# Transformer layer with rotary causal linear attention and ternary gated feed-forward

A Trainium2 kernel in raw Bass, and a series of changes to it. Each change is traced through the code, then its result is given.

The kernel processes a sequence of 1024 rows in eight chunks of 128. For each chunk it projects and rotates queries and keys, applies causal linear attention with a running `state`, projects the result, adds the residual and normalises it; a gated feed-forward with ternary weights then runs in two halves of 512 rows. Each engine has its own hand-written instruction stream: the PE does matmuls and transposes into PSUM, the scalar engine does activations and high-part copies, the vector engine does elementwise work and low parts, Pool helps with SBUF work, and the sync engine issues loads. Chunks 1 to 6 run in a loop of three trips with two chunks each, while the first and last chunks are unrolled around it. Order between engines comes only from semaphores: a `Stage` turns a chunk or half base and an index into the count that a reader awaits, and `ends` raises that count when the producing instruction completes.

## The inputs

The reference program's inputs, by name, type and shape:

~~~text
L0_attn_x: float32 [1, 1024, 256]
L0_attn_Wq: float32 [2048, 256]
L0_attn_Wk: float32 [512, 256]
L0_attn_Wv: float32 [512, 256]
L0_attn_Wo: float32 [256, 2048]
L0_ffn_w1: float32 [682, 256]
L0_ffn_w3: float32 [682, 256]
L0_ffn_w2: float32 [256, 682]
~~~

## The kernel

This version passes the check below. Parts that the changes do not touch are left out, as marked.

~~~python
from contextlib import ExitStack
import numpy as np
import concourse.bass as bass
from concourse import mybir
P = 128
F32 = mybir.dt.float32
F32R = mybir.dt.float32r
ALU = mybir.AluOpType
ACT = mybir.ActivationFunctionType
S, DM = 1024, 256
HEADS, KV_HEADS, HD = 16, 4, 128
REP = HEADS // KV_HEADS
HIDDEN = int(2 * DM * 4 / 3)
ROPE_BASE = 10000.0
DEN_EPS = 1e-6
LN_EPS = 1e-5
CHUNKS = S // P
KT = DM // P
GROUPS = KV_HEADS
GW = REP * HD
VW = HD + 1
VS = HD + 2
HALF = HD // 2
HALVES = 2
HALF_S = S // HALVES
TILES = HALF_S // P
HC = -(-HIDDEN // P)
HW = HIDDEN // HC + 1
HID = [min(HW, HIDDEN - j * HW) for j in range(HC)]
ROPE_W = HALF + HD
PIECE = KT * GW
LOOP = 4
FFN_LOOP = 12
class Stage:
    def __init__(self, sem, per, whole):
        self.sem, self.step, self.whole = sem, whole // per, whole
    def done(self, base, k=0):
        return base + self.whole + (k + 1) * self.step
    def part_done(self, base, k, part):
        return base + self.whole + k * self.step + (part + 1) * (self.step // 2)
def build(nc, x_seq, x_t, wq_t, wk_t, wv_t, wo_t, w1_t, w3_t, w2_t, tables, out):
    with ExitStack() as ctx:
        def sb(name, shape, dt=F32):
            return ctx.enter_context(nc.sbuf_tensor(name, shape, dt))
        def sem(name):
            return ctx.enter_context(nc.semaphore(name))
        def stage(name, per=1, whole=LOOP):
            return Stage(sem(name), per, whole)
# ... lines 49 to 119 left out
        ps = ctx.enter_context(nc.psum_tensor("ps", [P, 8, 512], F32))
# ... lines 121 to 207 left out
        def start_at_one_round(eng, *stages):
            for st in stages:
                eng.sem_inc(st.sem, st.whole)
        def skip_first_chunk(eng, *stages):
            start_at_one_round(eng, *stages)
        def ends(inst, st, parts=1):
            inst.then_inc(st.sem, st.step // parts)
        def before(c, g):
            return (c, g - 1) if g else (c - LOOP, GROUPS - 1)
        UNITS = ["k", 0, "v", 1, 2, 3]
        IN_SLOT = [["k", 0], ["v", 1], [2], [3]]
        ROTATED_IN_SLOT = [["k", 0], [1], [2], [3]]
        PRODUCTS = {"k": 0, 0: 1, 1: 0, 2: 1, 3: 0}
# ... lines 221 to 227 left out
        NW, NU = len(srcs), len(UNITS)
        BY_POOL = [4, 8, 9]
        BY_DVE = [0, 1, 2, 3, 6, 5, 7]
        def raw_piece(i):
            return slots[i % len(slots)].rearrange("p (k n) -> p k n", k=srcs[i].shape[1])
        def split_piece(i):
            if i < NU:
                return w_hi_u[:, i], w_lo_u[:, i]
            g = i - NU
            return wo_hi[:, REP * g:REP * (g + 1), :], wo_lo[:, REP * g:REP * (g + 1), :]
        def wait_low_split(eng, i):
            if i in BY_POOL:
                eng.wait_ge(g_wlo, BY_POOL.index(i) + 1)
            else:
                eng.wait_ge(v_wlo, BY_DVE.index(i) + 1)
        def bank(u):
            return proj_ps[UNITS.index(u) % 2]
        def rows_of(c):
            return bass.ds(c * (P // LOOP), P)
        PARTS = [slice(0, HALF_S // 2), slice(HALF_S // 2, HALF_S)]
        def r2(half, s):
            b = [kf[0], kf[1], probs, attn][half // FFN_LOOP * 2 + s // 2]
            return b[:, (s % 2) * DM:(s % 2 + 1) * DM]
        block = ctx.enter_context(nc.Block())
        @block.sync
        def _(sp):
            xt_src = x_t.rearrange("(k p) s -> p k s", p=P)
            early = 2 * P + ROPE_W
            def wait_used(i):
                wait_low_split(sp, i)
                if i < NU:
                    st = {"k": p_k, "v": p_v}.get(UNITS[i], p_q)
                    sp.wait_ge(st.sem, st.done(0, 0 if st is not p_q else UNITS[i]))
            def load_piece(i):
                if i >= len(slots):
                    wait_used(i - len(slots))
                sp.dma_start(raw_piece(i), srcs[i]).then_inc(s_w[i % len(slots)], 16)
# ... lines 265 to 271 left out
            for i in range(NU, NW):
                load_piece(i)
            sp.dma_start(x_all[:, :, :], x_seq.rearrange("(c p) d -> p c d", p=P)).then_inc(s_x, 16)
            for i in range(3, len(slots)):
                wait_used(i)
            kn = "p (k n) -> p k n"
            sp.dma_start(raw1.rearrange(kn, k=KT), w1_t.rearrange("(k p) n -> p k n", p=P)).then_inc(s_w1, 16)
            sp.dma_start(raw3.rearrange(kn, k=KT), w3_t.rearrange("(k p) n -> p k n", p=P)).then_inc(s_w3, 16)
            full = (HC - 1) * HW
            sp.dma_start(raw2[0:HW, 0:(HC - 1) * DM].rearrange("p (j n) -> p j n", n=DM),
# ... lines 282 to 290 left out
        def _(pe):
# ... lines 292 to 341 left out
            def turn_k(c, par, first=False):
                pe.wait_ge(v_kf.sem, v_kf.done(c))
                pe.wait_ge(a_q.sem, a_q.done(c, 0 if first else -1))
                for g in range(GROUPS):
                    last = nc.tensor.transpose(turn_ps[:, g * P:(g + 1) * P],
                                               kf[par][:, g * HD:(g + 1) * HD], ident)
                ends(last, p_kt)
            def scores(c, g, par):
# ... lines 350 to 358 left out
                ends(last, p_sc)
            def attend(c, g, par, no_state=False, last_chunk=False):
                pe.wait_ge(v_pr.sem, v_pr.done(c, g))
                pe.wait_ge(a_v.sem, a_v.done(c))
                if not last_chunk or g == 0:
                    pe.wait_ge(v_st.sem, v_st.done(c, g - 1))
                pe.wait_ge(v_at.sem, v_at.done(c, g - 1))
                for h in range(REP):
                    o = o_ps[:, h // 2, h % 2, 0:VW]
                    last = nc.tensor.matmul(o, probs[:, h * P:(h + 1) * P], v1[par][:, g, 0:VW],
                                            start=True, stop=no_state)
                    if not no_state:
                        last = nc.tensor.matmul(o, qf[g % 2][:, h * P:(h + 1) * P], state[:, g, 0:VW],
                                                start=False, stop=True)
                if not last_chunk:
                    last = nc.tensor.matmul(upd_ps, kf[par][:, g * HD:(g + 1) * HD],
                                            v1[par][:, g, 0:VW], start=True, stop=True)
                ends(last, p_o)
            def turn_attn(c, g):
                pe.wait_ge(v_at.sem, v_at.done(c, g))
                pe.wait_ge(v_al.sem, v_al.done(c, g - 1))
                if g == (2 if c is C7 else 1):
                    pe.wait_ge(v_xl.sem, v_xl.done(c - LOOP))
                for h in range(REP):
                    last = nc.tensor.transpose(at_ps[:, h * P:(h + 1) * P],
                                               attn[:, h * HD:(h + 1) * HD], ident)
                ends(last, p_at)
            def out_project(c, g):
                pe.wait_ge(v_al.sem, v_al.done(c, g))
                if g == 0:
                    pe.wait_ge(v_y.sem, v_y.done(c, -1))
                for h in range(REP):
                    hh = g * REP + h
                    parts = [(at_lo, wo_hi), (at_hi, wo_hi), (at_hi, wo_lo)]
                    for n, (ap, wp) in enumerate(parts):
                        last = nc.tensor.matmul(y_ps, ap[:, h * P:(h + 1) * P], wp[:, hh, :],
                                                start=(hh == 0 and n == 0),
                                                stop=(hh == HEADS - 1 and n == 2))
                if g == GROUPS - 1:
                    ends(last, p_y)
            def turn_x1(c):
                pe.wait_ge(v_x1.sem, v_x1.done(c))
                if c is C7:
                    pe.wait_ge(f_g.sem, f_g.done(H0, HC - 2))
                else:
                    pe.wait_ge(v_al.sem, v_al.done(c + LOOP, 1 if c is C6 else 0))
                dst = last_x1t_ps if c is C7 else at_ps
                for k in range(KT):
                    last = nc.tensor.transpose(dst[:, k * P:(k + 1) * P],
                                               x1c[:, k * P:(k + 1) * P], ident)
                ends(last, p_x1t)
            def hidden(half, j, pair):
                at = half // FFN_LOOP * HALF_S
                n = HID[j]
                for T, dst in zip((T1, T3), h_ps[pair]):
                    for k in range(KT):
                        for m, xp in enumerate([x1t_lo, x1t_hi]):
                            last = nc.tensor.matmul(dst[0:n, :], T[:, k, j * HW:j * HW + n],
                                                    xp[:, k, at:at + HALF_S],
                                                    start=(k == 0 and m == 0), stop=(k == KT - 1 and m == 1))
                ends(last, f_h)
            def down(half, j):
                in_parts = (half, j) == (H1, HC - 1)
                if not in_parts:
                    pe.wait_ge(f_gl.sem, f_gl.done(half, j))
                n = HID[j]
                for s in range(TILES):
                    if in_parts and s % 2 == 0:
                        pe.wait_ge(f_gl.sem, f_gl.part_done(half, j, s // 2))
                    for m, gp in enumerate([g_hi, g_lo]):
                        last = nc.tensor.matmul(y2_ps[s], gp[0:n, j, s * P:(s + 1) * P], T2[0:n, j, :],
# ... lines 430 to 432 left out
                if not in_parts:
                    ends(last, f_y)
            def slot(c, g, par, first=False, x1=True, new_w=(), new_wo=()):
                turn_q(c, g + 1) if g < GROUPS - 1 else turn_q(c + LOOP, 0)
                scores(c, g, par)
                if not first:
                    turn_attn(*before(c, g))
                for i in new_w:
                    wait_low_split(pe, i)
                for u in IN_SLOT[g]:
                    project(c + LOOP, u)
                if g == 2:
                    turn_k(c + LOOP, 1 - par)
                attend(c, g, par, no_state=not x1)
                for i in new_wo:
                    wait_low_split(pe, i)
                if not first:
                    out_project(*before(c, g))
                if g == 1 and x1:
                    turn_x1(c - LOOP)
# ... lines 453 to 455 left out
            pe.wait_ge(s_const, 16)
            turn_q(0, 0, first=True)
            project_first(NU - 2)
            turn_k(0, 0, first=True)
            project_first(NU - 1)
            pe.wait_ge(s_set, 1)
            pe.wait_ge(v_kt.sem, v_kt.done(0))
            slot(0, 0, 0, first=True, x1=False, new_w=(0, 1))
            slot(0, 1, 0, x1=False, new_w=(2, 3), new_wo=(NU,))
            slot(0, 2, 0, x1=False, new_w=(4,), new_wo=(NU + 1,))
# ... lines 466 to 469 left out
            pe.wait_ge(v_pr.sem, v_pr.done(0, 3))
            nc.tensor.matmul(score_ps[:, 0:4], ones[:, :], wsum[:, :], start=True, stop=True).then_inc(p_sum, 1)
            pe.wait_ge(v_scale, 2)
            with pe.Fori(LOOP, C7 - 2 * LOOP + 1, 2 * LOOP) as c:
                for g in range(GROUPS):
                    slot(c, g, 1)
                for g in range(GROUPS):
                    slot(c + LOOP, g, 0)
            for g in range(GROUPS):
                if g < GROUPS - 1:
                    turn_q(C7, g + 1)
                scores(C7, g, 1)
                turn_attn(*before(C7, g))
                if g == 1:
                    pe.wait_ge(v_t, 2)
                    pe.wait_ge(v_qr.sem, v_qr.done(C7, 3))
                elif g:
                    pe.wait_ge(f_g.sem, f_g.done(H0, g - 2))
                if g:
                    hidden(H0, g - 1, 0)
                if g == 2:
                    turn_x1(C6)
                attend(C7, g, 1, last_chunk=True)
                out_project(*before(C7, g))
            pe.wait_ge(a_q.sem, a_q.done(C7, 3))
            pe.wait_ge(v_pr.sem, v_pr.done(C7, 3))
            hidden(H0, 3, 1)
            turn_attn(C7, GROUPS - 1)
            pe.wait_ge(f_g.sem, f_g.done(H0, 2))
            hidden(H0, 4, 0)
            out_project(C7, GROUPS - 1)
            pe.wait_ge(f_g.sem, f_g.done(H0, 3))
            hidden(H0, 5, 1)
            pe.wait_ge(v_al.sem, v_al.done(C7, 3))
            pe.wait_ge(v_at.sem, v_at.done(C7, 3))
            pe.wait_ge(v_y.sem, v_y.done(C7))
            pe.wait_ge(v_t, 4)
            for j in range(HC - 2):
                down(H0, j)
            turn_x1(C7)
            down(H0, HC - 2)
            down(H0, HC - 1)
# ... lines 512 to 526 left out
        def _(act):
            start_at_one_round(act, a_x, a_q, a_qh, a_k, a_kt, a_v, a_at, a_x1, f_th, f_gh, f_o)
            def copy(out_ap, in_ap):
                return nc.scalar.activation(out_ap, in_ap, ACT.Copy)
            def split_x(c):
                if c is not LOOP:
                    act.wait_ge(p_q.sem, p_q.done(c, -1))
                ends(copy(xc_hi[:, :, :], xt_all[:, :, rows_of(c)]), a_x)
            def split_weight(i):
                act.wait_ge(s_w[i % len(slots)], 16 * (i // len(slots) + 1))
                copy(split_piece(i)[0], raw_piece(i)).then_inc(s_whi, 1)
            def q_parts(c, g, k_follows=True):
                act.wait_ge(p_qt.sem, p_qt.done(c, g))
                if g == GROUPS - 1 and k_follows:
                    act.wait_ge(v_kf.sem, v_kf.done(c + LOOP))
                else:
                    act.wait_ge(v_qf.sem, v_qf.done(c, g - 1))
                nc.scalar.activation(q_exp[:, :], turn_ps, ACT.Exp)
                ends(nc.scalar.activation(q_relu[:, :], turn_ps, ACT.Relu), a_q)
            def q_high(c, g):
                act.wait_ge(v_qf.sem, v_qf.done(c, g))
                act.wait_ge(p_sc.sem, p_sc.done(c, g - 1))
                ends(copy(q_hi[:, :], qf[g % 2][:, :]), a_qh)
            def k_parts(c):
                act.wait_ge(g_k.sem, g_k.done(c))
                act.wait_ge(v_qf.sem, v_qf.done(c - LOOP, 2))
                nc.scalar.activation(k_exp[:, :], k_rot[:, :], ACT.Exp)
                ends(nc.scalar.activation(k_relu[:, :], k_rot[:, :], ACT.Relu), a_k)
            def copy_v(c, par):
                act.wait_ge(p_v.sem, p_v.done(c))
                act.wait_ge(p_o.sem, p_o.done(c - 2 * LOOP, GROUPS - 1))
                ends(copy(v1[par][:, :, 0:HD], bank("v").rearrange("p (g d) -> p g d", g=GROUPS)), a_v)
            def split_kt(c, par):
                act.wait_ge(p_kt.sem, p_kt.done(c))
                ends(copy(kt_hi[par][:, :], turn_ps), a_kt)
            def split_attn(c, g):
                act.wait_ge(p_at.sem, p_at.done(c, g))
                ends(copy(at_hi[:, :], at_ps), a_at)
            def split_x1(c):
                act.wait_ge(p_x1t.sem, p_x1t.done(c))
                src = last_x1t_ps if c is C7 else at_ps[:, 0:DM]
                ends(copy(x1t_hi[:, :, rows_of(c)], src.rearrange("p (k s) -> p k s", k=KT)), a_x1)
            def slot(c, g, par, first=False, x1=True, sum_weights=False):
                nxt = (c, g + 1) if g < GROUPS - 1 else (c + LOOP, 0)
                if g == 0 and not first:
                    split_x(c + LOOP)
                q_parts(*nxt)
                if not first:
                    split_attn(*before(c, g))
                if sum_weights:
                    sum_w1()
                q_high(*nxt)
                if g == 1:
                    k_parts(c + LOOP)
                    copy_v(c + LOOP, 1 - par)
                    if x1:
                        split_x1(c - LOOP)
                if g == 2:
                    split_kt(c + LOOP, 1 - par)
            def sum_w1():
                act.wait_ge(s_w1, 16)
                act.wait_ge(s_set, 2)
                for piece in (7, 8):
                    wait_low_split(act, piece)
                nc.scalar.activation(waste[:, 0:N1], raw1, ACT.Abs, accum_out=wsum[:, 0:1]).then_inc(a_abs, 1)
            def sum_w2():
                full, p, q = (HC - 1) * DM, HID[0], HID[-1]
                act.wait_ge(s_w2, 32)
                act.wait_ge(a_abs, 1)
                nc.scalar.activation(waste[0:p, 0:full], raw2[0:p, 0:full], ACT.Abs,
                                     accum_out=wsum[0:p, 2:3]).then_inc(a_abs, 1)
                act.wait_ge(a_abs, 2)
                nc.scalar.activation(waste[0:q, full:N2], raw2[0:q, full:N2], ACT.Abs,
                                     accum_out=wsum[0:q, 3:4]).then_inc(a_abs, 1)
            def tanh(half, j, pair):
                n = HID[j]
                act.wait_ge(f_h.sem, f_h.done(half, j))
                if j >= 2:
                    act.wait_ge(f_a.sem, f_a.done(half, j - 2))
                ends(nc.scalar.activation(tanh_h[j % 2][0:n, :], h_ps[pair][0][0:n, :], ACT.Tanh,
                                          scale=scale[0:n, 6:7]), f_th)
            def split_gate(half, j):
                n = HID[j]
                act.wait_ge(f_g.sem, f_g.done(half, j))
                if half == H1:
                    act.wait_ge(f_y.sem, f_y.done(H0, j))
                ends(copy(g_hi[0:n, j, :], gate[j % 2][0:n, :]), f_gh)
            def split_last_gate(part):
                n, cols = HID[-1], PARTS[part]
                act.wait_ge(f_g.sem, f_g.part_done(H1, HC - 1, part))
                act.wait_ge(f_y.sem, f_y.done(H0, HC - 1))
                ends(copy(g_hi[0:n, HC - 1, cols], gate[(HC - 1) % 2][0:n, cols]), f_gh, 2)
            def normalise(half, s):
                act.wait_ge(f_nb.sem, f_nb.done(half, 1 if half == H0 else s // 2))
                row = half // FFN_LOOP * TILES + s
                ends(nc.scalar.activation(x_all[:, row, :], r2(half, s), ACT.Identity,
                                          bias=shift2[:, s:s + 1], scale=rstd2[:, s:s + 1]), f_o)
            skip_first_chunk(act, a_x)
            for i in range(4):
                split_weight(i)
            k_parts(0)
            copy_v(0, 0)
            act.wait_ge(v_kf.sem, v_kf.done(0))
            q_parts(0, 0, k_follows=False)
            q_high(0, 0)
            split_kt(0, 0)
            act.wait_ge(s_xt, 16)
            split_x(LOOP)
            split_weight(4)
            slot(0, 0, 0, first=True, x1=False)
            for i in (5, 6):
                split_weight(i)
            slot(0, 1, 0, x1=False)
            for i in (7, 8):
                split_weight(i)
            slot(0, 2, 0, x1=False)
            split_weight(9)
            slot(0, 3, 0, x1=False, sum_weights=True)
            sum_w2()
            with act.Fori(LOOP, C7 - 2 * LOOP + 1, 2 * LOOP) as c:
                for g in range(GROUPS):
                    slot(c, g, 1)
                for g in range(GROUPS):
                    slot(c + LOOP, g, 0)
            for g in range(GROUPS):
                if g < GROUPS - 1:
                    q_parts(C7, g + 1, k_follows=False)
                split_attn(*before(C7, g))
                if g < GROUPS - 1:
                    q_high(C7, g + 1)
                if g == 1:
                    act.wait_ge(g_q.sem, g_q.done(C7, 3))
                    act.wait_ge(v_scale, 3)
                if g:
                    tanh(H0, g - 1, 0)
                if g == 2:
                    split_x1(C6)
                if g:
                    split_gate(H0, g - 1)
            tanh(H0, 3, 1)
            split_attn(C7, GROUPS - 1)
            split_gate(H0, 3)
            tanh(H0, 4, 0)
            split_gate(H0, 4)
            tanh(H0, 5, 1)
            split_gate(H0, 5)
            split_x1(C7)
            for j in range(HC - 1):
                if j <= 1:
                    act.wait_ge(f_a.sem, f_a.done(H0, HC - 2 + j))
                tanh(H1, j, j % 2)
                if j >= 1:
                    split_gate(H1, j - 1)
                if j == HC - 2:
                    normalise(H0, 0)
                    normalise(H0, 1)
            tanh(H1, HC - 1, (HC - 1) % 2)
            split_gate(H1, HC - 2)
            for part in range(2):
                split_last_gate(part)
            for s in (2, 3):
                normalise(H0, s)
            for s in (0, 1):
                normalise(H1, s)
        @block.vector
        def _(dve):
            start_at_one_round(dve, v_x, v_kr, v_qr, v_kf, v_kt, v_qf, v_pr, v_rden, v_de, v_at, v_st,
                               v_al, v_y, v_bs, v_mv, v_ve, v_x1, v_xl, f_a, f_g, f_gl, f_r, f_bs,
                               f_mv, f_ve, f_nb)
            def split_x(c):
                dve.wait_ge(a_x.sem, a_x.done(c))
                ends(nc.vector.tensor_tensor(xc_lo[:, :, :], xt_all[:, :, rows_of(c)],
                                             xc_hi[:, :, :].bitcast(F32), ALU.subtract), v_x)
            def split_weight(i):
                hi, lo = split_piece(i)
                dve.wait_ge(s_whi, i + 1)
                nc.vector.tensor_tensor(lo, raw_piece(i), hi.bitcast(F32), ALU.subtract).then_inc(v_wlo, 1)
            def rotate(c, u):
                b = PRODUCTS[u]
                if u == "k":
                    dve.wait_ge(p_k.sem, p_k.done(c))
                    dve.wait_ge(g_q.sem, g_q.done(c, -1))
                else:
                    dve.wait_ge(p_q.sem, p_q.done(c, u))
                    if u == 1:
                        dve.wait_ge(g_k.sem, g_k.done(c))
                    else:
                        dve.wait_ge(g_q.sem, g_q.done(c, u - 2))
                cos = rope[:, bass.ds(c * (ROPE_W // LOOP), HALF)]
# ... lines 716 to 721 left out
                last = nc.vector.tensor_tensor(rs[b][:, :].rearrange(halves, t=2, e=HALF),
                                               bank(u).rearrange(halves, t=2, e=HALF)[:, :, ::-1, :],
                                               sin.to_broadcast([P, REP, 2, HALF]), ALU.mult)
                ends(last, v_kr if u == "k" else v_qr)
            def make_kf(c, par):
                dve.wait_ge(a_k.sem, a_k.done(c))
                dve.wait_ge(p_o.sem, p_o.done(c - 2 * LOOP, GROUPS - 1))
                ends(nc.vector.scalar_tensor_tensor(kf[par][:, :], k_exp[:, :], 1.0, k_relu[:, :],
                                                    ALU.min, ALU.add), v_kf)
            def split_kt(c, par):
                dve.wait_ge(a_kt.sem, a_kt.done(c))
                ends(nc.vector.tensor_tensor(kt_lo[par][:, :], turn_ps, kt_hi[par][:, :].bitcast(F32),
                                             ALU.subtract), v_kt)
            def make_qf(c, g):
                dve.wait_ge(a_q.sem, a_q.done(c, g))
                dve.wait_ge(p_o.sem, p_o.done(c, g - 2))
                ends(nc.vector.scalar_tensor_tensor(qf[g % 2][:, :], q_exp[:, :], 1.0, q_relu[:, :],
                                                    ALU.min, ALU.add), v_qf)
            def mask(c, g):
                dve.wait_ge(p_sc.sem, p_sc.done(c, g))
                dve.wait_ge(p_o.sem, p_o.done(c, g - 1))
                hq = "p (h q) -> p h q"
                ends(nc.vector.tensor_tensor(probs[:, :].rearrange(hq, h=REP),
                                             score_ps.rearrange(hq, h=REP),
                                             causal.unsqueeze(1).to_broadcast([P, REP, P]),
                                             ALU.mult), v_pr)
            def normalise(c, g, last_chunk=False):
                dve.wait_ge(p_o.sem, p_o.done(c, g))
                ends(nc.vector.tensor_scalar(den[:, :].rearrange("p (b h) -> p b h", b=2),
                                             o_ps[:, :, :, HD], DEN_EPS, None, ALU.add), v_de)
                if not last_chunk:
                    ends(nc.vector.tensor_tensor(state[:, g, 0:VW], upd_ps, state[:, g, 0:VW],
                                                 ALU.add), v_st)
                dve.wait_ge(v_de.sem, v_de.done(c, g))
                ends(nc.vector.reciprocal(rden[:, :], den[:, :]), v_rden)
                dve.wait_ge(v_rden.sem, v_rden.done(c, g))
                dve.wait_ge(p_at.sem, p_at.done(c, g - 1))
                rb = rden[:, :].rearrange("p (b h) -> p b h", b=2).unsqueeze(3).to_broadcast([P, 2, 2, HD])
                ends(nc.vector.tensor_tensor(attn[:, :].rearrange("p (b h d) -> p b h d", b=2, h=2),
                                             o_ps[:, :, :, 0:HD], rb, ALU.mult), v_at)
            def split_attn(c, g):
                dve.wait_ge(a_at.sem, a_at.done(c, g))
                ends(nc.vector.tensor_tensor(at_lo[:, :], at_ps, at_hi[:, :].bitcast(F32),
                                             ALU.subtract), v_al)
            def residual(c):
                dve.wait_ge(p_y.sem, p_y.done(c))
                ends(nc.vector.tensor_tensor(res[:, :].rearrange("p (a d) -> p a d", a=1),
                                             y_ps.rearrange("p (a d) -> p a d", a=1),
                                             x_all[:, bass.ds(c // LOOP, 1), :], ALU.add), v_y)
            def row_stats(c):
                dve.wait_ge(v_y.sem, v_y.done(c))
                ends(nc.vector.bn_stats(stats[:, :], res[:, :]), v_bs)
                dve.wait_ge(v_bs.sem, v_bs.done(c))
                ends(nc.vector.bn_aggr(mv[:, :], stats[:, :]), v_mv)
                dve.wait_ge(v_mv.sem, v_mv.done(c))
                ends(nc.vector.tensor_scalar(veps[:, :], mv[:, 1:2], LN_EPS, None, ALU.add), v_ve)
            def make_x1(c):
                dve.wait_ge(g_rs.sem, g_rs.done(c))
                dve.wait_ge(p_x1t.sem, p_x1t.done(c, -1))
                dve.wait_ge(g_x1.sem, g_x1.done(c, -1))
                ends(nc.vector.tensor_scalar(x1c[:, :], res[:, :], mv[:, 0:1], rstd[:, :],
                                             ALU.subtract, ALU.mult), v_x1)
            def split_x1(c):
                dve.wait_ge(a_x1.sem, a_x1.done(c))
                src = last_x1t_ps if c is C7 else at_ps[:, 0:DM]
                ends(nc.vector.tensor_tensor(x1t_lo[:, :, rows_of(c)],
                                             src.rearrange("p (k s) -> p k s", k=KT),
                                             x1t_hi[:, :, rows_of(c)].bitcast(F32), ALU.subtract), v_xl)
            def sum_w3():
                dve.wait_ge(s_w3, 16)
                dve.wait_ge(s_set, 2)
                nc.vector.tensor_reduce(wsum[:, 1:2], raw3, mybir.AxisListType.X, ALU.add,
                                        apply_absolute_value=True).then_inc(v_abs, 1)
            def slot(c, g, par, first=False, x1=True, weights=(), sum_weights=False):
                if g == 0 and not first:
                    split_x(c + LOOP)
                mask(c, g)
                if not first:
                    split_attn(*before(c, g))
                if g == 1 and x1:
                    make_x1(c - LOOP)
                make_qf(c, g + 1) if g < GROUPS - 1 else make_qf(c + LOOP, 0)
                for i in weights:
                    split_weight(i)
                if sum_weights:
                    sum_w3()
                if g == 1:
                    make_kf(c + LOOP, 1 - par)
                for u in ROTATED_IN_SLOT[g]:
                    rotate(c + LOOP, u)
                if g == 2:
                    split_kt(c + LOOP, 1 - par)
                normalise(c, g)
                if g == 0 and not first:
                    residual(c - LOOP)
                    row_stats(c - LOOP)
                if g == 1 and x1:
                    split_x1(c - LOOP)
            def ternary(n, w, t, s, below):
                dve.wait_ge(g_neg, n)
                nc.vector.scalar_tensor_tensor(t, w, scale[0:w.shape[0], 3 + s:4 + s], below,
                                               ALU.is_gt, ALU.subtract).then_inc(v_t, 1)
            def gate_low(half, j):
                n = HID[j]
                dve.wait_ge(f_gh.sem, f_gh.done(half, j))
                ends(nc.vector.tensor_tensor(g_lo[0:n, j, :], gate[j % 2][0:n, :],
                                             g_hi[0:n, j, :].bitcast(F32), ALU.subtract), f_gl)
            def last_gate_low(part):
                n, j, cols = HID[-1], HC - 1, PARTS[part]
                dve.wait_ge(f_gh.sem, f_gh.part_done(H1, j, part))
                ends(nc.vector.tensor_tensor(g_lo[0:n, j, cols], gate[j % 2][0:n, cols],
                                             g_hi[0:n, j, cols].bitcast(F32), ALU.subtract), f_gl, 2)
            def silu_part(half, j, pair):
                n = HID[j]
                dve.wait_ge(f_th.sem, f_th.done(half, j))
                if j:
                    dve.wait_ge(f_g.sem, f_g.done(half, j - 1))
                ends(nc.vector.scalar_tensor_tensor(gate_a[0:n, :], tanh_h[j % 2][0:n, :], 1.0,
                                                    h_ps[pair][0][0:n, :], ALU.add, ALU.mult), f_a)
            def make_gate(half, j, pair):
                n = HID[j]
                dve.wait_ge(f_a.sem, f_a.done(half, j))
                if j >= 2 and half == H0:
                    dve.wait_ge(f_gl.sem, f_gl.done(half, j - 2))
                ends(nc.vector.scalar_tensor_tensor(gate[j % 2][0:n, :], gate_a[0:n, :], scale[0:n, 7:8],
                                                    h_ps[pair][1][0:n, :], ALU.mult, ALU.mult), f_g)
            def last_silu_part(part):
                n, j, cols = HID[-1], HC - 1, PARTS[part]
                dve.wait_ge(f_th.sem, f_th.done(H1, j))
                dve.wait_ge(f_g.sem, f_g.done(H1, j - 1))
                ends(nc.vector.scalar_tensor_tensor(gate_a[0:n, cols], tanh_h[j % 2][0:n, cols], 1.0,
                                                    h_ps[j % 2][0][0:n, cols], ALU.add, ALU.mult), f_a, 2)
            def last_make_gate(part):
                n, j, cols = HID[-1], HC - 1, PARTS[part]
                dve.wait_ge(f_a.sem, f_a.part_done(H1, j, part))
                ends(nc.vector.scalar_tensor_tensor(gate[j % 2][0:n, cols], gate_a[0:n, cols],
                                                    scale[0:n, 7:8], h_ps[j % 2][1][0:n, cols],
                                                    ALU.mult, ALU.mult), f_g, 2)
            def residual2(half, tiles):
                for s in tiles:
                    row = half // FFN_LOOP * TILES + s
                    ends(nc.vector.scalar_tensor_tensor(r2(half, s), y2_ps[s], scale[:, 2:3],
                                                        x_all[:, row, :], ALU.mult, ALU.add), f_r)
            def stats_of_tiles(half, tiles, parts):
                for s in tiles:
                    dve.wait_ge(f_r.sem, f_r.done(half, s))
                    ends(nc.vector.bn_stats(stats2[:, s, :], r2(half, s)), f_bs)
# ... lines 869 to 871 left out
                dve.wait_ge(f_mv.sem, f_mv.done(half, tiles[-1]))
                at = slice(tiles[0], tiles[-1] + 1)
                last = nc.vector.tensor_scalar(veps2[:, at], mv2[:, at, 1], LN_EPS, None, ALU.add)
                last.then_inc(f_ve.sem, f_ve.step * parts)
            def shifts(half, tiles, parts):
                dve.wait_ge(f_rs.sem, f_rs.done(half, tiles[-1] // 2))
                at = slice(tiles[0], tiles[-1] + 1)
                last = nc.vector.scalar_tensor_tensor(shift2[:, at], mv2[:, at, 0], -1.0, rstd2[:, at],
                                                      ALU.mult, ALU.mult)
                last.then_inc(f_nb.sem, f_nb.step * parts)
            for par in range(2):
                nc.vector.memset(v1[par][:, :, HD:VS], 1.0)
# ... lines 884 to 887 left out
            skip_first_chunk(dve, v_x)
            split_weight(0)
            dve.wait_ge(s_const, 16)
            rotate(0, "k")
            split_weight(1)
            rotate(0, 0)
            make_kf(0, 0)
            rotate(0, 1)
            split_weight(2)
            make_qf(0, 0)
            rotate(0, 2)
# ... lines 899 to 902 left out
            dve.wait_ge(s_rope, 16)
            split_weight(3)
            slot(0, 0, 0, first=True, x1=False)
            dve.wait_ge(s_x, 16)
            slot(0, 1, 0, x1=False, weights=(6,))
            split_weight(5)
            split_weight(7)
            slot(0, 2, 0, x1=False)
            slot(0, 3, 0, x1=False, sum_weights=True)
            inv = 1.0 / (HIDDEN * DM)
            dve.wait_ge(p_sum, 1)
            nc.vector.tensor_scalar(scale[:, 0:3], score_ps[:, 0:3], inv, None, ALU.mult).then_inc(v_scale, 1)
            dve.wait_ge(v_scale, 1)
            nc.vector.scalar_tensor_tensor(scale[:, 2:3], score_ps[:, 3:4], inv, scale[:, 2:3],
                                           ALU.mult, ALU.add).then_inc(v_scale, 1)
            dve.wait_ge(v_scale, 2)
            nc.vector.tensor_scalar(scale[:, 3:6], scale[:, 0:3], 0.5, None, ALU.mult)
            nc.vector.tensor_scalar(scale[:, 8:11], scale[:, 0:3], -0.5, None, ALU.mult)
            nc.vector.tensor_scalar(scale[:, 6:7], scale[:, 0:1], 0.5, None, ALU.mult)
            nc.vector.tensor_scalar(scale[:, 7:8], scale[:, 0:1], scale[:, 1:2], 0.5, ALU.mult,
                                    ALU.mult).then_inc(v_scale, 1)
            with dve.Fori(LOOP, C7 - 2 * LOOP + 1, 2 * LOOP) as c:
                for g in range(GROUPS):
                    slot(c, g, 1)
                for g in range(GROUPS):
                    slot(c + LOOP, g, 0)
            full, at2 = (HC - 1) * DM, 2 * N1
            q = HID[-1]
            for g in range(GROUPS):
                mask(C7, g)
                split_attn(*before(C7, g))
                if g < GROUPS - 1:
                    make_qf(C7, g + 1)
                if g == 0:
                    dve.wait_ge(p_q.sem, p_q.done(C7, 3))
                    ternary(1, raw1, w_hi[:, 0:N1], 0, below1)
                if g == 1:
                    row_stats(C6)
                if g:
                    silu_part(H0, g - 1, 0)
                    make_gate(H0, g - 1, 0)
                if g == 2:
                    split_x1(C6)
                normalise(C7, g, last_chunk=True)
                if g == 0:
                    residual(C6)
                    ternary(2, raw3, w_hi[:, N1:2 * N1], 1, below3.bitcast(F32))
                if g == 1:
                    make_x1(C6)
                if g == 2:
                    ternary(3, raw2[0:HW, 0:full], w_hi[0:HW, at2:at2 + full], 2, below2[0:HW, 0:full])
                    ternary(4, raw2[0:q, full:N2], w_hi[0:q, at2 + full:at2 + N2], 2, below2[0:q, full:N2])
            silu_part(H0, 3, 1)
            make_gate(H0, 3, 1)
# ... lines 957 to 990 left out
            for part, tiles in enumerate((first_two, last_two)):
                dve.wait_ge(f_y.sem, f_y.part_done(H1, HC - 1, part))
                residual2(H1, tiles)
                stats_of_tiles(H1, tiles, 1)
# ... lines 995 to 1001 left out
        def _(pool):
            start_at_one_round(pool, g_k, g_q, g_ql, g_rs, g_x1, f_rs)
            def split_weight(i):
                hi, lo = split_piece(i)
                pool.wait_ge(s_whi, i + 1)
                nc.gpsimd.tensor_tensor(lo, raw_piece(i), hi.bitcast(F32), ALU.subtract).then_inc(g_wlo, 1)
# ... lines 1008 to 1018 left out
            def q_low(c, g):
                pool.wait_ge(a_qh.sem, a_qh.done(c, g))
                ends(nc.gpsimd.tensor_tensor(q_lo[:, :], qf[g % 2][:, :], q_hi[:, :].bitcast(F32),
                                             ALU.subtract), g_ql)
            def power(c):
                pool.wait_ge(v_ve.sem, v_ve.done(c))
                ends(nc.gpsimd.tensor_tensor(rstd[:, :], veps[:, :], neg_half[:, 0:1], ALU.pow), g_rs)
            def keep_x1(c):
                pool.wait_ge(v_x1.sem, v_x1.done(c))
                ends(nc.gpsimd.tensor_copy(x_all[:, bass.ds(c // LOOP, 1), :],
                                           x1c[:, :].rearrange("p (a d) -> p a d", a=1)), g_x1)
            def below(w, out, s, n):
                nc.gpsimd.tensor_scalar(out, w, scale[0:w.shape[0], 8 + s:9 + s], None,
                                        ALU.is_lt).then_inc(g_neg, 1)
            def gate_low(j):
                n = HID[j]
                pool.wait_ge(f_gh.sem, f_gh.done(H0, j))
                ends(nc.gpsimd.tensor_tensor(g_lo[0:n, j, :], gate[j % 2][0:n, :],
                                             g_hi[0:n, j, :].bitcast(F32), ALU.subtract), f_gl)
            def slot(c, g, first=False, x1=True):
                q_low(c, g + 1) if g < GROUPS - 1 else q_low(c + LOOP, 0)
                for u in ROTATED_IN_SLOT[g]:
                    add_rotation(c + LOOP, u)
                if g == 0 and not first:
                    power(c - LOOP)
                if g == 1 and x1:
                    keep_x1(c - LOOP)
# ... lines 1046 to 1062 left out
            with pool.Fori(LOOP, C7 - 2 * LOOP + 1, 2 * LOOP) as c:
                for g in range(GROUPS):
                    slot(c, g)
                for g in range(GROUPS):
                    slot(c + LOOP, g)
            pool.wait_ge(p_q.sem, p_q.done(C7, 3))
            below(raw3, below3, 1, 2)
            q_low(C7, 1)
# ... lines 1071 to 1088 left out
            for part in range(2):
                pool.wait_ge(f_ve.sem, f_ve.done(H1, part))
                at = slice(2 * part, 2 * part + 2)
                ends(nc.gpsimd.tensor_tensor(rstd2[:, at], veps2[:, at], neg_half[:, at], ALU.pow), f_rs)
# ... lines 1093 to 1101 left out
def kernel(L0_attn_x, L0_attn_Wq, L0_attn_Wk, L0_attn_Wv, L0_attn_Wo, L0_ffn_w1, L0_ffn_w3, L0_ffn_w2):
# ... lines 1103 to 1114 left out
    args = [nc.dram_tensor(n, a.shape, mybir.dt.from_np(a.dtype), kind="ExternalInput").ap()
            for n, a in arrays.items()]
    out = nc.dram_tensor("out", (S, DM), F32, kind="ExternalOutput").ap()
# ... lines 1118 to 1121 left out
~~~

## The check

Each version is built for the chip and then run in the instruction-level simulator with its race detector on. The run must end, and the outputs must be finite and agree with the reference within bounds. A version can fail by a data race (a PSUM bank conflict among them), a semaphore race, a deadlock, NaN or inf, wrong values, a read of memory that it has not written, or a refusal by the build. The simulator fills memory that was never written with NaN and refuses most reads of bytes that still belong to an earlier tile.

## Change 1, to the kernel above

~~~diff
--- before.py
+++ after.py
@@ -598,13 +598,13 @@
                 act.wait_ge(a_abs, 2)
                 nc.scalar.activation(waste[0:q, full:N2], raw2[0:q, full:N2], ACT.Abs,
                                      accum_out=wsum[0:q, 3:4]).then_inc(a_abs, 1)
-            def tanh(half, j, pair):
+            def tanh(half, j, pair, cols=slice(0, HALF_S), parts=1):
                 n = HID[j]
                 act.wait_ge(f_h.sem, f_h.done(half, j))
                 if j >= 2:
                     act.wait_ge(f_a.sem, f_a.done(half, j - 2))
-                ends(nc.scalar.activation(tanh_h[j % 2][0:n, :], h_ps[pair][0][0:n, :], ACT.Tanh,
-                                          scale=scale[0:n, 6:7]), f_th)
+                ends(nc.scalar.activation(tanh_h[j % 2][0:n, cols], h_ps[pair][0][0:n, cols], ACT.Tanh,
+                                          scale=scale[0:n, 6:7]), f_th, parts)
             def split_gate(half, j):
                 n = HID[j]
                 act.wait_ge(f_g.sem, f_g.done(half, j))
@@ -847,7 +847,7 @@
                                                     h_ps[pair][1][0:n, :], ALU.mult, ALU.mult), f_g)
             def last_silu_part(part):
                 n, j, cols = HID[-1], HC - 1, PARTS[part]
-                dve.wait_ge(f_th.sem, f_th.done(H1, j))
+                dve.wait_ge(f_th.sem, f_th.part_done(H1, j, part))
                 dve.wait_ge(f_g.sem, f_g.done(H1, j - 1))
                 ends(nc.vector.scalar_tensor_tensor(gate_a[0:n, cols], tanh_h[j % 2][0:n, cols], 1.0,
                                                     h_ps[j % 2][0][0:n, cols], ALU.add, ALU.mult), f_a, 2)
~~~

The change gives `tanh` optional `cols` and `parts` arguments and makes `last_silu_part` wait for `f_th.part_done(H1, j, part)` in place of `f_th.done(H1, j)`. Two things are to be checked: whether `f_th` reaches each value that `last_silu_part` awaits only after the columns of `tanh_h` it reads are written, and whether every existing `tanh` call still covers all its columns and raises `f_th` by a whole step.

`HC` is 6 and a feed-forward round is `FFN_LOOP` = 12, so a step of `f_th` is 2 and `f_th.done(H1, 4)` is 12 + 12 + 10 = 34. The single call `tanh(H1, HC - 1, (HC - 1) % 2)` takes the count from 34 to 36 in one increment at its completion. `last_silu_part(0)` awaits `part_done(H1, 5, 0)` = 24 + 10 + 1 = 35, and `last_silu_part(1)` awaits 36. The count never stands at 35, so both waits open at 36. By then all 512 columns of `tanh_h[1]` are written and the activation's read of `h_ps[1][0]` has ended.

Every call of `tanh` in the scalar stream passes three arguments. `cols` is then `slice(0, HALF_S)`, which is 512 columns, the width that `hidden` fills in each buffer of `h_ps`. `parts` is 1, and `ends` adds `st.step // parts` = 2. `silu_part` still awaits `f_th.done(half, j)`, a whole number of such steps, and `f_a.done(half, j - 2)` still protects `tanh_h[j % 2]` from being overwritten early.

Verdict: it passes the check.

Result: the version passed the check.

## Change 2, to the kernel above

~~~diff
--- before.py
+++ after.py
@@ -921,6 +921,7 @@
             nc.vector.tensor_scalar(scale[:, 6:7], scale[:, 0:1], 0.5, None, ALU.mult)
             nc.vector.tensor_scalar(scale[:, 7:8], scale[:, 0:1], scale[:, 1:2], 0.5, ALU.mult,
                                     ALU.mult).then_inc(v_scale, 1)
+            dve.wait_ge(s_x, 16)
             with dve.Fori(LOOP, C7 - 2 * LOOP + 1, 2 * LOOP) as c:
                 for g in range(GROUPS):
                     slot(c, g, 1)
@@ -928,14 +929,14 @@
                     slot(c + LOOP, g, 0)
             full, at2 = (HC - 1) * DM, 2 * N1
             q = HID[-1]
+            raw3_k, below3_k = [a.rearrange("p (k n) -> p k n", k=KT) for a in (raw3, below3.bitcast(F32))]
+            dve.wait_ge(p_q.sem, p_q.done(C7, 3))
+            ternary(1, raw1, w_hi[:, 0:N1], 0, below1)
             for g in range(GROUPS):
                 mask(C7, g)
                 split_attn(*before(C7, g))
                 if g < GROUPS - 1:
                     make_qf(C7, g + 1)
-                if g == 0:
-                    dve.wait_ge(p_q.sem, p_q.done(C7, 3))
-                    ternary(1, raw1, w_hi[:, 0:N1], 0, below1)
                 if g == 1:
                     row_stats(C6)
                 if g:
~~~

The change moves `ternary(1, ...)` and its `p_q` wait ahead of the vector engine's last-chunk loop, adds a wait on `s_x`, and defines two views that nothing shown uses. Two things are to be checked: whether `p_q.done(C7, 3)` and the first `g_neg` increment are reached without `mask(C7, 0)` having run, and whether all reads of `w_hi[:, 0:N1]` by projections have ended before `ternary` overwrites it.

`Fori(LOOP, C7 - 2 * LOOP + 1, 2 * LOOP)` runs c = 4, 12, 20, so the vector engine's last loop slot is `slot(C6, 3)`. Its `rotate(C7, 3)` has already waited for `p_q.done(C7, 3)`, and `s_x` was awaited for 16 ahead of `slot(0, 1, ...)`; the added wait and the moved one both pass at once. In Pool's last loop slot, `q_low(C7, 0)` needs `q_high(C7, 0)`, hence `make_qf(C7, 0)`, and the rotation uses products of `rotate(C7, 3)`; both are issued inside the vector loop. Pool then passes `p_q.done(C7, 3)` and runs `below(raw3, below3, 1, 2)`, an increment of `g_neg`. Value 1 is reached with `mask(C7, 0)` still to come, and Pool's stream is unchanged, so 1 stands for the same instruction.

`IN_SLOT[3]` is `[3]`, so `project(C7, 3)` is the last projection of the last chunk. Matmuls complete in program order, as the TensorE page of the Trainium skill states, so `p_q.done(C7, 3)` covers every earlier projection. That wait stands directly before `ternary(1, ...)`, and `hidden` still follows `v_t` at 2.

Verdict: it passes the check.

Result: the version passed the check.

## Change 3, on top of change 1

~~~diff
--- before.py
+++ after.py
@@ -680,7 +680,8 @@
                 if j == HC - 2:
                     normalise(H0, 0)
                     normalise(H0, 1)
-            tanh(H1, HC - 1, (HC - 1) % 2)
+            for part in range(2):
+                tanh(H1, HC - 1, (HC - 1) % 2, PARTS[part], 2)
             split_gate(H1, HC - 2)
             for part in range(2):
                 split_last_gate(part)
~~~

The change issues the last `tanh` of `H1` as two instructions, one for each column range in `PARTS`, each raising `f_th` by half a step. Two things are to be checked: whether `f_th.part_done(H1, j, part)` is reached only after that part of `tanh_h` is written, and whether the scalar and vector engines never access the same bank of `h_ps` at the same time.

After `tanh(H1, 4, 0)` the count of `f_th` is 12 + 12 + 10 = 34. The first new `tanh` writes columns 0 to 255 of `tanh_h[1]` and adds `st.step // 2` = 1, giving 35; the second writes columns 256 to 511, giving 36. The scalar queue is strict FIFO, as the Trainium skill's PSUM page states. `last_silu_part(0)` awaits 35 and `last_silu_part(1)` awaits 36, so each finds its columns of `tanh_h` written.

`hidden` fills `h_ps[1][0]` with 512 fp32 columns, 2 KiB, one whole bank. The second `tanh` awaits the same `f_h` and `f_a` values as the first, so it follows directly and reads columns 256 to 511 of that bank on partitions 0 to 111. At 35, `last_silu_part(0)` is released too: its other wait, `f_g.done(H1, j - 1)`, counts the vector engine's own `make_gate`. It reads columns 0 to 255 of the same bank on the same partitions. No line orders these reads, and the PSUM page counts two engines reading one bank and quadrant at once as a collision, even on disjoint columns.

Verdict: it fails with a data race.

Result: the version failed with a data race.

~~~text
PsumBankConflict: PSUM bank conflict (core 0): DVE READ(ps) and the earlier Activation READ(ps) both use PSUM bank 2, partitions 0-31, and nothing orders them: the earlier instruction is Activation instruction #213 and engine DVE is only synchronized with Activation instructions through #212. Two engines may not access one 2048-byte PSUM bank within the same 32-partition quadrant at the same time, reads included and whether or not their bytes overlap (here partitions 0-111 on Activation and 0-111 on DVE): the bank is one single-ported RAM per partition and the hardware does not arbitrate. On trn2 the NEFF runs to completion and NRT reports TRAINIUM_NC_ERROR_TYPE_PSUM_COLLISION (NRT_EXEC_COMPLETED_WITH_ERR, code 1004), a colliding read can return corrupted data and a colliding Activation or DVE write is mostly dropped; measured for every pairing of a PE write, an Activation read or write and a DVE read or write in one block, clean across quadrants and across banks. Order the two with a semaphore wait, or put them on different banks. (neuron-cc's scheduler fences such pairs, in a pass concourse does not run; Tile serializes the accesses to each PSUM bank.)
[cut]
~~~

## Change 4, on top of change 1

~~~diff
--- before.py
+++ after.py
@@ -680,7 +680,8 @@
                 if j == HC - 2:
                     normalise(H0, 0)
                     normalise(H0, 1)
-            tanh(H1, HC - 1, (HC - 1) % 2)
+            for part in range(2):
+                tanh(H1, HC - 1, (HC - 1) % 2, PARTS[part], 2)
             split_gate(H1, HC - 2)
             for part in range(2):
                 split_last_gate(part)
@@ -847,7 +848,7 @@
                                                     h_ps[pair][1][0:n, :], ALU.mult, ALU.mult), f_g)
             def last_silu_part(part):
                 n, j, cols = HID[-1], HC - 1, PARTS[part]
-                dve.wait_ge(f_th.sem, f_th.part_done(H1, j, part))
+                dve.wait_ge(f_th.sem, f_th.done(H1, j))
                 dve.wait_ge(f_g.sem, f_g.done(H1, j - 1))
                 ends(nc.vector.scalar_tensor_tensor(gate_a[0:n, cols], tanh_h[j % 2][0:n, cols], 1.0,
                                                     h_ps[j % 2][0][0:n, cols], ALU.add, ALU.mult), f_a, 2)
~~~

The change issues the last `tanh` of `H1` in two column parts and makes both `last_silu_part` calls wait for `f_th.done(H1, j)`. Two things are to be checked: whether the two half-step increments bring `f_th` to that value only after all columns of `tanh_h` are written, and whether the scalar and vector engines never access the same bank of `h_ps` at the same time.

`f_th` stands at 12 + 12 + 10 = 34 after `tanh(H1, 4, 0)`. The two new instructions write columns 0 to 255 and 256 to 511 of `tanh_h[1]`, each adding `st.step // 2` = 1 at its completion, so the count goes 34, 35, 36. Both `last_silu_part` calls await `f_th.done(H1, 5)` = 12 + 12 + 12 = 36. That value takes both increments, so all 512 columns are written first.

Each buffer of `h_ps` holds 512 fp32 columns, which the Trainium skill's PSUM page gives as one bank. Both `tanh` instructions read `h_ps[1][0]` after `f_a.done(H1, 3)`, when the vector engine's reading of chunk 3 there has ended. They also follow `f_h.done(H1, 5)`, when the PE has filled both buffers of pair 1. While they run, the vector engine's work on chunk 4 reads pair 0, in other banks. At 36 both activation reads have ended, and only then does the vector engine read chunk 5 in `h_ps[1][0]`. The scalar instructions behind them, `split_gate`, `split_last_gate` and `normalise`, use `gate`, `g_hi`, `x_all` and `r2`, none of them in `h_ps`, so no two accesses to the bank overlap.

Verdict: it passes the check.

Result: the version passed the check.
